# A change to a kernel

A Trainium2 kernel in raw Bass. Each change is traced through the code before it is run; then its result is given, and at the end why.

## The inputs

From the reference program:

~~~python
kernel_name = 'mk_conv_attn_hybrid_d2_conv_nchw128_r4_524494'
~~~

The reference program's inputs, by name, type and shape:

~~~text
x: float32 [8, 32, 16, 16]
L0_conv_w_off: float32 [18, 32, 3, 3]
L0_conv_b_off: float32 [18]
L0_conv_w_dcn: float32 [32, 32, 3, 3]
L1_attn_v_matrix: float32 [4, 8, 1, 32, 32]
L1_attn_q_matrix: float32 [4, 8, 1, 32, 32]
L1_ffn_gate_w: float32 [16, 32]
L1_ffn_gate_b: float32 [16]
L1_ffn_weight1: float32 [16, 33, 128]
L1_ffn_weight2: float32 [16, 129, 32]
~~~

## The kernel

This version passes the check below. Parts that the changes do not touch are left out, as marked.

~~~python
from contextlib import ExitStack
import numpy as np
import concourse.bass as bass
from concourse import mybir
F32 = mybir.dt.float32
ACT = mybir.ActivationFunctionType
ALU = mybir.AluOpType
AX = mybir.AxisListType
B, C, H, W = 8, 32, 16, 16
T = H * W
TAPS, KS = 9, 3
LAYERS, HEADS = 4, 8
E, HID, TOPK = 16, 128, 8
EPS = 1e-5
P = 128
GB = P // C
G = B // GB
PAIRS = GB // 2
BR = 4
BLOCKS = H // BR
BP = BR * W
UNITS = PAIRS * BLOCKS
WR = P // W
DENSE_ROWS = (0, WR)
LOCAL_ROWS = tuple(min(max(BR * j - 2, 0), H - WR) for j in range(BLOCKS))
NW = len(LOCAL_ROWS)
OC = 2 * TAPS
HATS = {"local": 4, "dense": 2}
RING = 3
# ... lines 30 to 54 left out
FIRST = ("identity", "pick_offsets")
def build(nc, ap):
# ... lines 57 to 59 left out
    with ExitStack() as ctx:
        def sb(name, shape):
            return ctx.enter_context(nc.sbuf_tensor(name, shape, F32))
        def sem(name):
            return ctx.enter_context(nc.semaphore(name))
        table = sb("table", [P, all_w])
        at = {}
# ... lines 67 to 70 left out
        ident = at["identity"]
        same_image3 = at["same_image"].rearrange("p (b c) -> p b c", b=GB)
# ... lines 73 to 78 left out
        v_t = sb("v_t", [P, LAYERS, 2, C])
        gate_w = sb("gate_w", [P, G, P])
        gate_c = sb("gate_c", [P, G, P])
# ... lines 82 to 98 left out
        is_far = ctx.enter_context(nc.sbuf_tensor("is_far", [1, 1], mybir.dt.int32))
        hat_y = sb("hat_y", [P, G, UNITS * TAPS * H])
        hat_x = sb("hat_x", [P, G, UNITS * TAPS * W])
        hats = sb("hats", [P, 2 * TAPS * T])
        wts = sb("wts", [P, 2, BLOCKS * TAPS * 2 * P])
        samp = sb("samp", [P, 2, 2, T])
        samp8 = sb("samp8", [P, T])
# ... lines 106 to 108 left out
        ln_r = sb("ln_r", [P, 2, G, GB])
        ln_rep = sb("ln_rep", [P, 2, E, G, GB])
        z_t = [[sb(f"z_t{n}_{g}", [P, 2, P]) for g in range(G)] for n in range(2)]
        z = [sb(f"z{g}", [P, T]) for g in range(G)]
        gram = [sb(f"gram{g}", [P, P]) for g in range(G)]
        qg = [sb(f"qg{g}", [P, HEADS * C]) for g in range(G)]
        step = [sb(f"step{g}", [P, P]) for g in range(G)]
        step_c = [sb(f"step_c{g}", [P, P]) for g in range(G)]
        ga = [sb(f"ga{g}", [P, P]) for g in range(G)]
        x2 = [sb(f"x2_{g}", [P, T]) for g in range(G)]
        raw = sb("raw", [P, T])
        logit = sb("logit", [P, T])
        logit_r = sb("logit_r", [P, T])
        top = sb("top", [P, TOPK])
        neg_max = sb("neg_max", [P, 2])
# ... lines 124 to 127 left out
        route_t = sb("route_t", [P, 2, P])
        pool_d = sb("pool_d", [P, GB, G * E])
        pool_e = sb("pool_e", [P, E, B])
        hid_d = sb("hid_d", [P, 4, 4 * 5 * B])
        ex_d = sb("ex_d", [P, B, C])
        y = [sb(f"y{g}", [P, T]) for g in range(G)]
        bank = [ctx.enter_context(nc.psum_tensor(f"bank{i}", [P, 512], F32)) for i in range(8)]
        ring = bank[:RING]
        smp_ps = [bank[3], bank[4]]
        s8_ps = bank[5]
        conv_ps = bank[6]
        tok_ps = [bank[7], bank[6]]
        ch_ps = [bank[3], bank[2]]
        chain_ps = [bank[0], bank[1]]
        raw_ps = bank[0]
        scale_ps = bank[1]
        route_ps = [bank[1], bank[5]]
        pool_ps = bank[4]
        y_ps = [bank[3], bank[2]]
        warm_ps = bank[7]
        s = {n: sem(n) for n in (
            "x0_in", "x1_in", "tab0_in", "tab1_in", "woff_in", "wk_in", "qv_in", "ffn_in",
            "warm_set", "hid_set", "eps_set", "pad_set", "gn_var", "gn_std", "pad_done", "gn_done", "off_mm", "off_done", "gnt_mm",
            "gnt_done", "offt_mm", "offt_done", "dist_x", "abs_x", "hat_x", "dist_y", "abs_y", "hat_y", "near_n",
            "near_mm", "near_done", "prod", "tr_bank", "evac", "smp_mm", "smp0_done", "smp1_done",
            "s8_done", "conv_mm", "co_mm", "x1_done",
            "gate_mm", "gate_done", "raw_mm", "raw_done", "recip_done", "scale_rep", "scale_mm", "logit_done", "top_done", "prob_done", "route_done", "rt_mm", "rt_done",
            "pl_mm", "pl_done", "sp_mm", "sp_done", "hid_mm", "hid_done", "ex_mm", "ex_done",
            "y_mm", "y_done", "y1_done", "out_done", "vector_op", "act_table")}
        for n in ("ln_mm", "ln_sq", "ln_var", "ln_std", "zt_done", "z_tr", "z_done", "gram_mm", "gram_done",
                  "qg_mm", "qg_done", "step_mm", "step_done", "comp_done", "ga_mm", "ga_done",
                  "move_mm", "move_done", "next_mm", "att_mm", "x2_done"):
            s[n] = [sem(f"{n}{g}") for g in range(G)]
        block = ctx.enter_context(nc.Block())
        def windows(mode, j):
            return (j,) if mode == "local" else (0, NW - 1)
        def hats_of(mode, u):
            size = TAPS * P * len(windows(mode, 0))
            at_u = u % HATS[mode] * size
            return hats[:, at_u:at_u + size]
        def banks(mode, n, j):
            nw = len(windows(mode, 0))
            return n * TAPS * nw * BLOCKS // 4 + -(-TAPS * nw * (j + 1) // 4)
        PN = G * PAIRS
        U = PN * BLOCKS
        @block.sync
        def _(sp):
# ... lines 175 to 181 left out
            sp.dma_start(q_t[:], ap["q_t"]).then_inc(s["qv_in"], 16)
            sp.dma_start(v_t[:], ap["v_t"]).then_inc(s["qv_in"], 16)
            sp.dma_start(gate_w[:], ap["gate_w"]).then_inc(s["ffn_in"], 16)
            sp.dma_start(gate_b[:], ap["gate_b"]).then_inc(s["ffn_in"], 16)
            sp.dma_start(w1[:], ap["w1"]).then_inc(s["ffn_in"], 16)
# ... lines 187 to 192 left out
        FFN_IN = 16 * 6
        PARTS = ((0, (0,)), (0, (1,)), (1, (0, 1)))
        def part_of(buf, k):
            g, pairs = PARTS[k]
            size = BLOCKS * TAPS * W
            return buf[:, g, pairs[0] * size:(pairs[-1] + 1) * size]
        def distance_x(eng, k):
            g, pairs = PARTS[k]
            n = len(pairs) * BLOCKS
            o = off_t[:, g, pairs[0] * BLOCKS * TAPS:(pairs[-1] + 1) * BLOCKS * TAPS, 1]
            eng.tensor_tensor(
                part_of(hat_x, k).rearrange("p (u n) -> p u n", u=n).rearrange("p u (k q) -> p u k q", k=TAPS),
                at["dx_base"].rearrange("p (k q) -> p k q", k=TAPS).unsqueeze(1).broadcast_to([P, n, TAPS, W]),
                o.rearrange("p (u k) -> p u k", k=TAPS).unsqueeze(3).broadcast_to([P, n, TAPS, W]),
                ALU.add).then_inc(s["dist_x"], 1)
        def distance_y(eng, k):
            g, pairs = PARTS[k]
            n = len(pairs)
            o = off_t[:, g, pairs[0] * BLOCKS * TAPS:(pairs[-1] + 1) * BLOCKS * TAPS, 0]
            eng.tensor_tensor(
                part_of(hat_y, k).rearrange("p (r n) -> p r n", r=n).rearrange("p r (u q) -> p r u q", q=H),
                at["dy_base"].rearrange("p (u q) -> p u q", q=H).unsqueeze(1).broadcast_to([P, n, BLOCKS * TAPS, H]),
                o.rearrange("p (r u) -> p r u", r=n).unsqueeze(3).broadcast_to([P, n, BLOCKS * TAPS, H]),
                ALU.add).then_inc(s["dist_y"], 1)
# ... lines 217 to 231 left out
        def _(dve):
            count = [0]
            def link(ins):
                count[0] += 1
                ins.then_inc(s["vector_op"], 1)
                dve.wait_ge(s["vector_op"], count[0])
            def issue(ins):
                count[0] += 1
                ins.then_inc(s["vector_op"], 1)
                return count[0]
            def group_norm(g):
                dve.wait_ge(s["x0_in"] if g == 0 else s["x1_in"], 16)
                link(dve.bn_stats(gn_stats[:, g, :], x_in[g][:]))
                r = gn_r
                dve.bn_aggr(gn_mv[:, g, :], gn_stats[:, g, :]).then_inc(s["gn_var"], 1)
                dve.wait_ge(s["gn_std"], g + 1)
                link(dve.reciprocal(r[:, g, 4:5], r[:, g, 1:2]))
                dve.wait_ge(s["pad_set"], g + 1)
                dve.tensor_scalar(gn_pad[g][:, 1:H + 1, 1:W + 1], x_in[g][:].rearrange("p (h w) -> p h w", h=H),
                                  gn_mv[:, g, 0:1], r[:, g, 4:5], ALU.subtract, ALU.mult).then_inc(s["pad_done"], 1)
            def largest(g):
                dve.wait_ge(s["off_done"], g + 1)
                link(dve.tensor_reduce(near_max[:, g:g + 1], off[g][:], AX.X, ALU.max, apply_absolute_value=True))
            def count_near():
                dve.tensor_scalar(near_max[:], near_max[:], 1.0, 0.0, ALU.is_le, ALU.add,
                                  accum_out=near_n[:]).then_inc(s["near_n"], 1)
            def decide():
                dve.wait_ge(s["near_mm"], 1)
                dve.tensor_scalar(is_far[:], bank[6][0:1, 0:1], float(G * GB * TAPS), None,
                                  ALU.is_lt).then_inc(s["near_done"], 1)
            def hat(buf, k, absd, done):
                dve.wait_ge(s[absd], k + 1)
                d = part_of(buf, k)
                dve.tensor_scalar(d, d, 1.0, 1.0, ALU.min, ALU.subtract).then_inc(s[done], 1)
            def product(mode, u):
                nr, g, v = WR if mode == "local" else H, u // UNITS, u % UNITS
                if u in (0, BLOCKS, UNITS):
                    part = (0, BLOCKS, UNITS).index(u)
                    dve.wait_ge(s["hat_x"], part + 1)
                    dve.wait_ge(s["hat_y"], part + 1)
                old = u - HATS[mode]
                if old >= 0:
                    dve.wait_ge(s["tr_bank"], banks(mode, old // BLOCKS, old % BLOCKS))
                r0 = LOCAL_ROWS[v % BLOCKS] if mode == "local" else 0
                hy = hat_y[:, g, v * TAPS * H:(v + 1) * TAPS * H].rearrange("p (k q) -> p k q", k=TAPS)[:, :, r0:r0 + nr]
                hx = hat_x[:, g, v * TAPS * W:(v + 1) * TAPS * W].rearrange("p (k q) -> p k q", k=TAPS)
                out = hats_of(mode, u).rearrange("p (k m) -> p k m", k=TAPS).rearrange("p k (r q) -> p k r q", q=W)
                for taps in ((slice(0, 4), slice(4, TAPS)) if u == 0 else (slice(0, TAPS),)):
                    n = taps.stop - taps.start
                    dve.tensor_tensor(out[:, taps], hy[:, taps].unsqueeze(3).broadcast_to([P, n, nr, W]),
                                      hx[:, taps].unsqueeze(2).broadcast_to([P, n, nr, W]),
                                      ALU.mult).then_inc(s["prod"], 1)
            def sampled(n):
                dve.wait_ge(s["smp_mm"], n + 1)
                if n >= 1:
                    dve.wait_ge(s["conv_mm"], n)
                dve.tensor_copy(samp[:, 0].rearrange("p k t -> p (k t)"), smp_ps[0][:]).then_inc(s["smp0_done"], 1)
            def x1_sum(g):
                dve.wait_ge(s["co_mm"], g + 1)
                dve.tensor_tensor(x1[g][:], conv_ps[:, 0:T], x_in[g][:], ALU.add).then_inc(s["x1_done"], 1)
            def convolve(mode):
                for u in range(U):
                    product(mode, u)
                    n, j = divmod(u, BLOCKS)
                    if j == 2 and n >= 1:
                        sampled(n - 1)
                    if u == 2:
                        hat(hat_x, 1, "abs_x", "hat_x")
                    if u == 3:
                        hat(hat_y, 1, "abs_y", "hat_y")
                    if u == BLOCKS + 1:
                        hat(hat_x, 2, "abs_x", "hat_x")
                    if u == BLOCKS + 3:
                        hat(hat_y, 2, "abs_y", "hat_y")
                    if u == UNITS + 3:
                        x1_sum(0)
                    if u == UNITS + 6:
                        ln_variance(0, 0)
                    if u == UNITS + 7:
                        ln_scale(0)
                gram_copy(0)
                sampled(PN - 1)
                x1_sum(G - 1)
            seg = lambda a: a.rearrange("p (s c) -> p s c", c=C)
            def ln_variance(n, g):
                st = lambda k: ln_s[:, n, k, g, :]
                dve.wait_ge(s["ln_sq"][g], n + 1)
                dve.tensor_reduce(st(1), seg(ln_sq[g][:]), AX.X, ALU.add).then_inc(s["ln_var"][g], 1)
            def ln_scale(g):
                st = lambda k: ln_s[:, 0, k, g, :]
                dve.wait_ge(s["ln_std"][g], 1)
                link(dve.reciprocal(st(6), st(3)))
                dve.tensor_tensor(seg(z_t[0][g][:].rearrange("p h q -> p (h q)")), seg(tok_ps[g][:, 0:T]),
                                  st(6).unsqueeze(2).broadcast_to([P, 2 * GB, C]), ALU.mult).then_inc(s["zt_done"][g], 1)
            def token_scale(g):
                dve.wait_ge(s["ln_std"][g], 2)
                dve.reciprocal(ln_r[:, :, g, :], ln_s[:, 1, 3, g, :].rearrange("p (h b) -> p h b", h=2)).then_inc(s["recip_done"], 1)
                dve.wait_ge(s["recip_done"], g + 1)
                for h in range(2):
                    dve.tensor_copy(ln_rep[:, h, :, g, :], ln_r[:, h, g, :].unsqueeze(1).broadcast_to([P, E, GB])).then_inc(s["scale_rep"], 1)
                dve.tensor_tensor(z_t[1][g][:].rearrange("p h (b c) -> p h b c", b=GB),
                                  tok_ps[g][:, 0:T].rearrange("p (h b c) -> p h b c", h=2, b=GB),
                                  ln_r[:, :, g, :].unsqueeze(3).broadcast_to([P, 2, GB, C]),
                                  ALU.mult).then_inc(s["zt_done"][g], 1)
            def gram_copy(g):
                dve.wait_ge(s["gram_mm"][g], 1)
                dve.tensor_copy(gram[g][:], tok_ps[g][:, 2 * P:3 * P]).then_inc(s["gram_done"][g], 1)
            def chain_step(l, g):
                dve.wait_ge(s["step_mm"][g], l + 1)
                dve.scalar_tensor_tensor(out=step[g][:].rearrange("p (b c) -> p b c", b=GB),
                                         in0=chain_ps[g][:, T:T + C].unsqueeze(1).broadcast_to([P, GB, C]),
                                         scalar=1.0 / (T * HEADS), in1=same_image3, op0=ALU.mult,
                                         op1=ALU.mult).then_inc(s["step_done"][g], 1)
                if l < LAYERS - 1:
                    dve.tensor_scalar(step_c[g][:].rearrange("p (b c) -> p b c", b=GB),
                                      chain_ps[g][:, T:T + C].unsqueeze(1).broadcast_to([P, GB, C]),
                                      1.0 / (T * HEADS), None, ALU.mult).then_inc(s["comp_done"][g], 1)
            def chain_gram(l, g):
                dve.wait_ge(s["ga_mm"][g], l + 1)
                dve.tensor_tensor(ga[g][:], chain_ps[g][:, T + C:T + C + P], at["same_image"],
                                  ALU.mult).then_inc(s["ga_done"][g], 1)
            def x2_sum(g):
                dve.wait_ge(s["att_mm"][g], 1)
                dve.tensor_tensor(x2[g][:], ch_ps[g][:, 0:T], x1[g][:], ALU.add).then_inc(s["x2_done"][g], 1)
            def experts():
                dve.wait_ge(s["scale_mm"], 1)
                dve.wait_ge(s["raw_done"], 1)
                dve.tensor_tensor(logit[:], scale_ps[:, 0:T], raw[:], ALU.mult).then_inc(s["logit_done"], 1)
                dve.wait_ge(s["logit_done"], 1)
                dve.max(top[:], logit[:]).then_inc(s["top_done"], 1)
                dve.wait_ge(s["top_done"], 1)
                link(dve.tensor_scalar(neg_max[:, 0:1], top[:, 0:1], gate_b[:, 0:1], -1.0, ALU.add, ALU.mult))
                dve.tensor_scalar(neg_max[:, 1:2], neg_max[:, 0:1], gate_b[:, 0:1], None, ALU.add).then_inc(s["top_done"], 1)
                link(dve.match_replace(logit_r[:], top[:], logit[:], -3.0e38))
                issue(dve.tensor_tensor(chosen[:], logit[:], logit_r[:], ALU.not_equal))
                dve.wait_ge(s["prob_done"], 1)
                link(dve.reciprocal(prob_s[:, 1:2], prob_s[:, 0:1]))
                for h in range(2):
                    q = slice(h * P, (h + 1) * P)
                    dve.scalar_tensor_tensor(out=route[:, q], in0=prob[:, q], scalar=prob_s[:, 1:2], in1=chosen[:, q],
                                             op0=ALU.mult, op1=ALU.mult).then_inc(s["route_done"], 1)
                dve.wait_ge(s["pl_mm"], 1)
                dve.tensor_tensor(pool_d[:], pool_ps[:, 0:G * E].unsqueeze(1).broadcast_to([P, GB, G * E]), same_image3,
                                  ALU.mult).then_inc(s["pl_done"], 1)
                dve.wait_ge(s["sp_mm"], 1)
                dve.tensor_tensor(pool_e[:].rearrange("p e (g b) -> p g e b", g=G),
                                  bank[5][:, 0:P].rearrange("p (b g e) -> p g e b", b=GB, g=G),
                                  at["quarter_expert"].unsqueeze(1).unsqueeze(3).broadcast_to([P, G, E, GB]),
                                  ALU.mult).then_inc(s["sp_done"], 1)
                dve.wait_ge(s["ex_mm"], 1)
                for g in range(G):
                    b = slice(g * GB, (g + 1) * GB)
                    dve.tensor_tensor(ex_d[:, b], bank[7][:, 0:C].unsqueeze(1).broadcast_to([P, GB, C]),
                                      at["own_image"][:, b].unsqueeze(2).broadcast_to([P, GB, C]),
                                      ALU.mult).then_inc(s["ex_done"], 1)
                dve.wait_ge(s["y_mm"], 1)
                dve.tensor_copy(y[0][:], y_ps[0][:, 0:T]).then_inc(s["y_done"], 1)
# ... lines 389 to 405 left out
            with dve.If(far_flag):
                convolve("dense")
            count[0] = links
            with dve.Else():
                convolve("local")
            chain_step(0, 0)
            ln_variance(0, 1)
            chain_gram(0, 0)
            ln_scale(1)
            gram_copy(1)
            for l in range(1, LAYERS):
                chain_step(l, 0)
                if l < LAYERS - 1:
                    chain_gram(l, 0)
                chain_step(l - 1, 1)
                chain_gram(l - 1, 1)
            x2_sum(0)
            ln_variance(1, 0)
            chain_step(LAYERS - 1, 1)
            token_scale(0)
            x2_sum(1)
            ln_variance(1, 1)
            token_scale(1)
# ... lines 429 to 431 left out
        def _(act):
# ... lines 433 to 435 left out
            def group_norm(g):
                act.wait_ge(s["gn_var"], g + 1)
                act.activation(gn_r[:, g, 1:2], gn_mv[:, g, 1:2], ACT.Sqrt, bias=eps[:, 0:1]).then_inc(s["gn_std"], 1)
            def contiguous(g):
                act.wait_ge(s["pad_done"], g + 1)
                act.copy(gn[g][:].rearrange("p (h w) -> p h w", h=H),
                         gn_pad[g][:, 1:H + 1, 1:W + 1]).then_inc(s["gn_done"], 1)
            def offsets(g):
                act.wait_ge(s["off_mm"], g + 1)
                if g == 0:
                    act.wait_ge(s["woff_in"], 32)
                act.activation(off[g][:], bank[g][0:GB * OC, 0:T], ACT.Identity,
                               bias=b_off[0:GB * OC, 0:1]).then_inc(s["off_done"], 1)
            def windows_t(g):
                act.wait_ge(s["gnt_mm"], g + 1)
                act.copy(gn_t[g][:].rearrange("p w q -> p (w q)"), bank[2 + g][:]).then_inc(s["gnt_done"], 1)
            def magnitude(buf, k, dist, absd):
                act.wait_ge(s[dist], k + 1)
                d = part_of(buf, k)
                act.activation(d, d, ACT.Abs).then_inc(s[absd], 1)
            def sampled(n):
                act.wait_ge(s["smp_mm"], n + 1)
                if n >= 1:
                    act.wait_ge(s["conv_mm"], n)
                act.copy(samp[:, 1].rearrange("p k t -> p (k t)"), smp_ps[1][:]).then_inc(s["smp1_done"], 1)
                g, pr = divmod(n, PAIRS)
                if pr == PAIRS - 1:
                    if g:
                        act.wait_ge(s["co_mm"], g)
                    act.copy(samp8[:], s8_ps[:, 0:T]).then_inc(s["s8_done"], 1)
            def convolve(mode):
                nw = len(windows(mode, 0))
                per = TAPS * BLOCKS * nw // 4
                for n in range(PN):
                    if n >= 2:
                        act.wait_ge(s["smp_mm"], n - 1)
                    for i in range(per):
                        if n >= 1 and i == 2 * TAPS * nw // 4:
                            sampled(n - 1)
                        if n == PN - 1 and i == TAPS * nw // 4:
                            ln_square(0, 0)
                        if n == PN - 1 and i == 3 * TAPS * nw // 4:
                            ln_root(0, 0)
                        if n == 0 and i == 3 * TAPS * nw // 4:
                            magnitude(hat_x, 2, "dist_x", "abs_x")
                        if n == 1 and i == 2 * TAPS * nw // 4:
                            magnitude(hat_y, 2, "dist_y", "abs_y")
                        f = n * per + i
                        act.wait_ge(s["tr_bank"], f + 1)
                        act.copy(wts[:, n % 2, 512 * i:512 * i + 512], ring[f % RING][:]).then_inc(s["evac"], 1)
                sampled(PN - 1)
            def ln_square(n, g):
                act.wait_ge(s["ln_mm"][g], n + 1)
                act.activation(ln_sq[g][:], tok_ps[g][:, 0:T], ACT.Square).then_inc(s["ln_sq"][g], 1)
            def ln_root(n, g):
                act.wait_ge(s["ln_var"][g], n + 1)
                act.activation(ln_s[:, n, 3, g, :], ln_s[:, n, 1, g, :], ACT.Sqrt, bias=eps[:, 0:1],
                               scale=1.0 / C).then_inc(s["ln_std"][g], 1)
            def z_copy(g):
                act.wait_ge(s["z_tr"][g], 1)
                act.copy(z[g][:], ch_ps[g][:, 0:T]).then_inc(s["z_done"][g], 1)
            def chain_heads(l, g):
                act.wait_ge(s["qg_mm"][g], l + 1)
                act.copy(qg[g][:], chain_ps[g][:, 0:T]).then_inc(s["qg_done"][g], 1)
            def chain_next(l, g):
                act.wait_ge(s["next_mm"][g], l + 1)
                act.copy(gram[g][:], chain_ps[g][:, T + C:T + C + P]).then_inc(s["gram_done"][g], 1)
            def chain_move(l, g):
                act.wait_ge(s["move_mm"][g], l + 1)
                act.copy(z[g][:], ch_ps[g][:, 0:T]).then_inc(s["move_done"][g], 1)
            def gate_center():
                act.wait_ge(s["gate_mm"], 1)
                act.copy(gate_c[:].rearrange("p g n -> p (g n)"), bank[4][:, 0:G * P]).then_inc(s["gate_done"], 1)
            for g in range(G):
                group_norm(g)
            for g in range(G):
                contiguous(g)
            offsets(0)
            magnitude(hat_x, 0, "dist_x", "abs_x")
# ... lines 515 to 520 left out
            act.wait_ge(s["offt_mm"], 2)
            act.copy(off_t[:, 1].rearrange("p u a -> p (u a)"), bank[5][:, 0:UNITS * OC]).then_inc(s["offt_done"], 1)
            act.wait_ge(s["near_done"], 1)
            far_flag = act.value_load(is_far[0:1, 0:1], min_val=0, max_val=1)
            with act.If(far_flag):
                convolve("dense")
            with act.Else():
                convolve("local")
            chain_heads(0, 0)
            z_copy(0)
            ln_square(0, 1)
            ln_root(0, 1)
            chain_next(0, 0)
            chain_move(0, 0)
            chain_heads(1, 0)
            chain_heads(0, 1)
            z_copy(1)
            gate_center()
            for l in range(1, LAYERS):
                if l < LAYERS - 1:
                    chain_next(l, 0)
                chain_next(l - 1, 1)
                if l < LAYERS - 1:
                    chain_move(l, 0)
                    chain_heads(l + 1, 0)
                chain_move(l - 1, 1)
                chain_heads(l, 1)
            ln_square(1, 0)
            ln_root(1, 0)
            ln_square(1, 1)
            act.wait_ge(s["raw_mm"], 1)
            act.copy(raw[:], raw_ps[:, 0:T]).then_inc(s["raw_done"], 1)
            ln_root(1, 1)
            act.wait_ge(s["act_table"], 1)
# ... lines 555 to 560 left out
            for h in range(2):
                act.wait_ge(s["rt_mm"], h + 1)
                act.copy(route_t[:, h, :], route_ps[h][:, 0:P]).then_inc(s["rt_done"], 1)
            act.wait_ge(s["hid_mm"], 1)
            act.wait_ge(s["hid_set"], 1)
            act.activation(hid_d[:].rearrange("p q (e n) -> p q e n", e=4)[:, :, :, 0:B],
                           bank[6][:, 0:P].rearrange("p (q e n) -> p q e n", q=4, e=4), ACT.Gelu).then_inc(s["hid_done"], 1)
            act.wait_ge(s["y_mm"], 2)
            act.copy(y[1][:], y_ps[1][:, 0:T]).then_inc(s["y1_done"], 1)
            act.wait_ge(s["y1_done"], 1)
            act.dma_start(ap["out"][1], y[1][:]).then_inc(s["out_done"], 16)
        @block.tensor
        def _(pe):
            def keep_busy(n):
                pe.wait_ge(s["warm_set"], 1)
                for _ in range(n):
                    pe.matmul(warm_ps[:, 0:T], warm[:, 0:P], warm[:], start=True, stop=True)
            def fill(n, out):
                for _ in range(n):
                    pe.matmul(out[:, 0:P], warm[:, 0:P], warm[:, 0:P], start=True, stop=True)
            def offsets(g, taps):
                pe.wait_ge(s["pad_done"], g + 1)
                if g == 0:
                    pe.wait_ge(s["woff_in"], 32)
                for t in taps:
                    dy, dx = divmod(t, KS)
                    mm = pe.matmul(bank[g][0:GB * OC, 0:T], w_off[:, t, :], gn_pad[g][:, dy:dy + H, dx:dx + W],
                                   start=(t == 0), stop=(t == TAPS - 1))
                if t == TAPS - 1:
                    mm.then_inc(s["off_mm"], 1)
            def windows_t(g):
                pe.wait_ge(s["gn_done"], g + 1)
                for w, r in enumerate(LOCAL_ROWS):
                    mm = pe.transpose(bank[2 + g][:, w * P:(w + 1) * P], gn[g][:, r * W:(r + WR) * W], ident)
                mm.then_inc(s["gnt_mm"], 1)
            def offsets_t(g):
                pe.wait_ge(s["off_done"], g + 1)
                if g == 0:
                    pe.wait_ge(s["tab0_in"], 16)
                out = bank[4 + g][:, 0:UNITS * OC].rearrange("p (r j c) -> p r j c", r=PAIRS, j=BLOCKS)
                pick = at["pick_offsets"][0:GB * OC].rearrange("p (r i c) -> p r i c", r=PAIRS, i=2)
                for j in range(BLOCKS):
                    for i in range(2):
                        mm = pe.matmul(out[i * BP:(i + 1) * BP, :, j, :], off[g][:, j * BP:(j + 1) * BP],
                                       pick[:, :, i, :], start=True, stop=True)
                mm.then_inc(s["offt_mm"], 1)
            def count_near():
                pe.wait_ge(s["tab1_in"], 16)
                pe.wait_ge(s["near_n"], 1)
                pe.matmul(bank[6][0:1, 0:1], near_n[:], at["row_channels"][0:GB * OC, :], start=True,
                          stop=True).then_inc(s["near_mm"], 1)
            def transposes(mode, u, half):
                n, j = divmod(u, BLOCKS)
                nw = len(windows(mode, 0))
                per = TAPS * BLOCKS * nw // 4
                pe.wait_ge(s["prod"], half + 1 if u == 0 else u + 2)
                for i in (range(4 * nw), range(4 * nw, TAPS * nw))[half]:
                    slot = j * TAPS * nw + i
                    f = n * per + slot // 4
                    if slot % 4 == 0 and f >= RING:
                        pe.wait_ge(s["evac"], f - RING + 1)
                    mm = pe.transpose(ring[f % RING][:, (slot % 4) * P:(slot % 4 + 1) * P],
                                      hats_of(mode, u)[:, i * P:(i + 1) * P], ident)
                    if slot % 4 == 3:
                        mm.then_inc(s["tr_bank"], 1)
            def sample(mode, u, i):
                n, j = divmod(u, BLOCKS)
                g, pr = divmod(n, PAIRS)
                nw = len(windows(mode, 0))
                if j == 0 and n:
                    pe.wait_ge(s[f"smp{i}_done"], n)
                if j == 0 and pr == 0 and g:
                    pe.wait_ge(s["s8_done"], g)
                pe.wait_ge(s["evac"], banks(mode, n, j))
                w = wts[:, n % 2, 0:BLOCKS * TAPS * nw * P].rearrange("q (j k m) -> q j k m", j=BLOCKS, k=TAPS)
                w = w.rearrange("q j k (h i p) -> q j k h i p", h=nw, i=2)
                b = 2 * pr + i
                for h, win in enumerate(windows(mode, j)):
                    lhs = gn_t[g][:, win, b * C:(b + 1) * C]
                    for jj in range(4):
                        pe.matmul(
                            smp_ps[i][jj * C:(jj + 1) * C, :].rearrange("p (k t) -> p k t", k=2)[:, :, j * BP:(j + 1) * BP],
                            lhs, w[:, j, jj:TAPS - 1:4, h, i, :], start=(h == 0), stop=(h == nw - 1),
                            tile_position=(0, jj * C))
                    mm = pe.matmul(s8_ps[b * C:(b + 1) * C, j * BP:(j + 1) * BP], lhs, w[:, j, TAPS - 1, h, i, :],
                                   start=(h == 0), stop=(h == nw - 1), tile_position=(0, b * C))
                if j == BLOCKS - 1 and i == 1:
                    mm.then_inc(s["smp_mm"], 1)
            def contract(n):
# ... lines 650 to 662 left out
                if pr == PAIRS - 1:
                    pe.wait_ge(s["s8_done"], g + 1)
                    pe.matmul(conv_ps[:, 0:T], w_k8[:], samp8[:], start=False, stop=True,
                              skip_group_check=True).then_inc(s["co_mm"], 1)
            def convolve(mode):
                pe.wait_ge(s["gnt_done"], G)
                for u in range(U):
                    transposes(mode, u, 0)
                    transposes(mode, u, 1)
                    if u > BLOCKS and u % BLOCKS == 2:
                        contract(u // BLOCKS - 1)
                    if u >= 2:
                        sample(mode, u - 2, 0)
                        sample(mode, u - 2, 1)
                    if u == UNITS + 3:
                        center(0, 0)
                for u in range(U - 2, U):
                    for i in range(2):
                        sample(mode, u, i)
                    if u == U - 2:
                        gram_start(0)
                pe.wait_ge(s["qv_in"], 32)
                chain_heads(0, 0)
                contract(PN - 1)
            def center(n, g):
                src = (x1, x2)[n]
                if n == 0:
                    pe.wait_ge(s["x1_done"], g + 1)
                else:
                    pe.wait_ge(s["x2_done"][g], 1)
                for h in range(2):
                    mm = pe.matmul(tok_ps[g][:, h * P:(h + 1) * P], src[g][:, h * P:(h + 1) * P], at["center"],
                                   start=True, stop=True)
                mm.then_inc(s["ln_mm"][g], 1)
            def gram_start(g):
                pe.wait_ge(s["zt_done"][g], 1)
                for b in range(GB):
                    q = slice(b * C, (b + 1) * C)
                    for h in range(2):
                        for r in range(4):
                            mm = pe.matmul(tok_ps[g][r * C:(r + 1) * C, 2 * P + b * C:2 * P + (b + 1) * C], z_t[0][g][:, h, q],
                                           z_t[0][g][:, h, q], start=(h == 0), stop=(h == 1), tile_position=(0, r * C),
                                           skip_group_check=True)
                mm.then_inc(s["gram_mm"][g], 1)
            def z_back(g):
                pe.wait_ge(s["zt_done"][g], 1)
                for h in range(2):
                    mm = pe.transpose(ch_ps[g][:, h * P:(h + 1) * P], z_t[0][g][:, h, :], ident)
                mm.then_inc(s["z_tr"][g], 1)
            def chain_heads(l, g):
                pe.wait_ge(s["gram_done"][g], l + 1)
                for b in range(GB):
                    for r in range(4):
                        rows = slice(r * C, (r + 1) * C)
                        mm = pe.matmul(chain_ps[g][rows, b * 2 * C:(b + 1) * 2 * C], gram[g][rows, b * C:(b + 1) * C],
                                       q_t[rows, l, :], start=True, stop=True, tile_position=(r * C, r * C),
                                       skip_group_check=True)
                mm.then_inc(s["qg_mm"][g], 1)
            def chain_part(l, g):
                pe.wait_ge(s["qg_done"][g], l + 1)
                pe.matmul(chain_ps[g][:, T:T + C], ident, at["step_identity"], start=True, stop=False, skip_group_check=True)
                for half in range(2):
                    for b in range(GB):
                        at_b = b * 2 * C + half * C
                        mm = pe.matmul(chain_ps[g][b * C:(b + 1) * C, T:T + C], qg[g][:, at_b:at_b + C], v_t[:, l, half, :],
                                       start=False, stop=(half == 1), tile_position=(0, b * C), skip_group_check=True)
                mm.then_inc(s["step_mm"][g], 1)
            def chain_gram(l, g):
                pe.wait_ge(s["step_done"][g], l + 1)
                if l < LAYERS - 1:
                    pe.wait_ge(s["comp_done"][g], l + 1)
                pe.matmul(chain_ps[g][:, T + C:T + C + P], gram[g][:], step[g][:], start=True,
                          stop=True).then_inc(s["ga_mm"][g], 1)
            def chain_next(l, g):
                pe.wait_ge(s["ga_done"][g], l + 1)
                pe.matmul(chain_ps[g][:, T + C:T + C + P], step_c[g][:], ga[g][:],
                          start=True, stop=True).then_inc(s["next_mm"][g], 1)
            def chain_move(l, g):
                pe.wait_ge(s["step_done"][g], l + 1)
                if l:
                    pe.wait_ge(s["move_done"][g], l)
                else:
                    pe.wait_ge(s["z_done"][g], 1)
                pe.matmul(ch_ps[g][:, 0:T], step[g][:], z[g][:], start=True, stop=True).then_inc(s["move_mm"][g], 1)
            def attend(g):
                pe.wait_ge(s["step_done"][g], LAYERS)
                pe.wait_ge(s["move_done"][g], LAYERS - 1)
                pe.matmul(ch_ps[g][:, 0:T], step[g][:], z[g][:], start=True, stop=True).then_inc(s["att_mm"][g], 1)
            def gate_center():
                pe.wait_ge(s["ffn_in"], FFN_IN)
                for g in range(G):
                    mm = pe.matmul(bank[4][:, g * P:(g + 1) * P], at["center"], gate_w[:, g, :], start=True, stop=True)
                mm.then_inc(s["gate_mm"], 1)
            def gate(g):
                if g == 0:
                    pe.wait_ge(s["gate_done"], 1)
                mm = pe.matmul(raw_ps[:, 0:T], gate_c[:, g, :], x2[g][:], start=(g == 0), stop=(g == G - 1))
                if g == G - 1:
                    mm.then_inc(s["raw_mm"], 1)
            def experts():
                pe.wait_ge(s["scale_rep"], 2 * G)
                for h in range(2):
                    mm = pe.transpose(scale_ps[:, h * P:(h + 1) * P], ln_rep[:, h].rearrange("p e g b -> p (e g b)"), ident)
                mm.then_inc(s["scale_mm"], 1)
                for g in range(G):
                    pe.matmul(y_ps[g][:, 0:T], ident, x2[g][:], start=True, stop=False, skip_group_check=True)
                fill(8, bank[4])
                for h in range(2):
                    pe.wait_ge(s["route_done"], h + 1)
                    pe.transpose(route_ps[h][:, 0:P], route[:, h * P:(h + 1) * P], ident).then_inc(s["rt_mm"], 1)
                pe.matmul(bank[6][:, 0:P], b1[:], at["expert_columns"][0:E, :], start=True, stop=False,
                          skip_group_check=True)
                pe.wait_ge(s["rt_done"], 2)
# ... lines 776 to 803 left out
                for g in range(G):
                    pe.wait_ge(s["ex_done"], g + 1)
                    pe.matmul(y_ps[g][:, 0:T], ex_d[:, g * GB:(g + 1) * GB, :].rearrange("p b o -> p (b o)"), route[:],
                              start=False, stop=True, skip_group_check=True).then_inc(s["y_mm"], 1)
            keep_busy(5)
            offsets(0, range(TAPS))
# ... lines 810 to 820 left out
                convolve("dense")
            with pe.Else():
                convolve("local")
            z_back(0)
            chain_part(0, 0)
            center(0, 1)
            chain_gram(0, 0)
            chain_move(0, 0)
            chain_next(0, 0)
            gram_start(1)
            chain_heads(1, 0)
            chain_heads(0, 1)
            z_back(1)
            chain_part(1, 0)
            gate_center()
            for l in range(1, LAYERS):
                if l < LAYERS - 1:
                    chain_gram(l, 0)
                chain_part(l - 1, 1)
                if l < LAYERS - 1:
                    chain_next(l, 0)
                    chain_move(l, 0)
                else:
                    attend(0)
                chain_gram(l - 1, 1)
                if l < LAYERS - 1:
                    chain_heads(l + 1, 0)
                chain_move(l - 1, 1)
                chain_next(l - 1, 1)
                if l < LAYERS - 1:
                    chain_part(l + 1, 0)
                chain_heads(l, 1)
            center(1, 0)
            chain_part(LAYERS - 1, 1)
            gate(0)
            attend(1)
            center(1, 1)
            gate(1)
            experts()
def kernel(x, L0_conv_w_off, L0_conv_b_off, L0_conv_w_dcn, L1_attn_v_matrix, L1_attn_q_matrix,
           L1_ffn_gate_w, L1_ffn_gate_b, L1_ffn_weight1, L1_ffn_weight2):
# ... lines 862 to 874 left out
    a["b_off"][:GB * OC, 0] = np.tile(np.asarray(L0_conv_b_off), GB)
# ... lines 876 to 897 left out
    ap = {n: nc.dram_tensor("in_" + n, v.shape, F32, kind="ExternalInput").ap() for n, v in a.items()}
    ap["out"] = nc.dram_tensor("out", (G, P, T), F32, kind="ExternalOutput").ap()
# ... lines 900 to 903 left out
~~~

## The check

Each version is built for the chip and then run in the instruction-level simulator with its race detector on. The run must end, and the outputs must be finite and agree with the reference within bounds. A version can fail by a data race, a semaphore race, a deadlock, NaN or inf, wrong values, a read of memory that it has not written, or a refusal by the build. The simulator fills memory that was never written with NaN and refuses most reads of bytes that still belong to an earlier tile. The race detector takes semaphore waits and drains, with what follows from them, as order. Queue order serves between TensorE's matmuls and transposes, except in the row-tile case below; on another engine it does not order a compute instruction's write after an earlier compute instruction's read, whatever the distance. It also counts as data races, when nothing orders them, two engines on one PSUM bank and 32-partition quadrant, reads included; two matmuls from different row tiles of one tiling mode into one bank and quadrant; and two Pool instructions in which different Q7 cores both read or both write the same 16 partitions, the cores being counted from each operand's start partition. A wait on an engine's compute instruction covers its earlier compute instructions. Most reads of SBUF or PSUM bytes last written under another tensor's name are refused, padding included.

## Change 1, to the kernel above

~~~diff
--- before.py
+++ after.py
@@ -112,9 +112,8 @@
         z = [sb(f"z{g}", [P, T]) for g in range(G)]
         gram = [sb(f"gram{g}", [P, P]) for g in range(G)]
         qg = [sb(f"qg{g}", [P, HEADS * C]) for g in range(G)]
-        step = [sb(f"step{g}", [P, P]) for g in range(G)]
-        step_c = [sb(f"step_c{g}", [P, P]) for g in range(G)]
-        ga = [sb(f"ga{g}", [P, P]) for g in range(G)]
+        step = [sb(f"step{g}", [P, C]) for g in range(G)]
+        ga = [sb(f"ga{g}", [P, C]) for g in range(G)]
         x2 = [sb(f"x2_{g}", [P, T]) for g in range(G)]
         raw = sb("raw", [P, T])
         logit = sb("logit", [P, T])
@@ -131,7 +130,9 @@
         hid_d = sb("hid_d", [P, 4, 4 * 5 * B])
         ex_d = sb("ex_d", [P, B, C])
         y = [sb(f"y{g}", [P, T]) for g in range(G)]
-        bank = [ctx.enter_context(nc.psum_tensor(f"bank{i}", [P, 512], F32)) for i in range(8)]
+        banks03 = ctx.enter_context(nc.psum_tensor("banks03", [P, 4, 512], F32))
+        bank = [banks03[:, i] for i in range(4)]
+        bank += [ctx.enter_context(nc.psum_tensor(f"bank{i}", [P, 512], F32)) for i in range(4, 8)]
         ring = bank[:RING]
         smp_ps = [bank[3], bank[4]]
         s8_ps = bank[5]
@@ -139,6 +140,8 @@
         tok_ps = [bank[7], bank[6]]
         ch_ps = [bank[3], bank[2]]
         chain_ps = [bank[0], bank[1]]
+        step_ps = [bank[4], bank[5]]
+        next_ps = [banks03[:, :, 512 - (2 - g) * C:512 - (1 - g) * C] for g in range(G)]
         raw_ps = bank[0]
         scale_ps = bank[1]
         route_ps = [bank[1], bank[5]]
@@ -155,7 +158,7 @@
             "pl_mm", "pl_done", "sp_mm", "sp_done", "hid_mm", "hid_done", "ex_mm", "ex_done",
             "y_mm", "y_done", "y1_done", "out_done", "vector_op", "act_table")}
         for n in ("ln_mm", "ln_sq", "ln_var", "ln_std", "zt_done", "z_tr", "z_done", "gram_mm", "gram_done",
-                  "qg_mm", "qg_done", "step_mm", "step_done", "comp_done", "ga_mm", "ga_done",
+                  "qg_mm", "qg_done", "step_mm", "step_done", "ga_mm", "ga_done",
                   "move_mm", "move_done", "next_mm", "att_mm", "x2_done"):
             s[n] = [sem(f"{n}{g}") for g in range(G)]
         block = ctx.enter_context(nc.Block())
@@ -338,18 +341,11 @@
                 dve.tensor_copy(gram[g][:], tok_ps[g][:, 2 * P:3 * P]).then_inc(s["gram_done"][g], 1)
             def chain_step(l, g):
                 dve.wait_ge(s["step_mm"][g], l + 1)
-                dve.scalar_tensor_tensor(out=step[g][:].rearrange("p (b c) -> p b c", b=GB),
-                                         in0=chain_ps[g][:, T:T + C].unsqueeze(1).broadcast_to([P, GB, C]),
-                                         scalar=1.0 / (T * HEADS), in1=same_image3, op0=ALU.mult,
-                                         op1=ALU.mult).then_inc(s["step_done"][g], 1)
-                if l < LAYERS - 1:
-                    dve.tensor_scalar(step_c[g][:].rearrange("p (b c) -> p b c", b=GB),
-                                      chain_ps[g][:, T:T + C].unsqueeze(1).broadcast_to([P, GB, C]),
-                                      1.0 / (T * HEADS), None, ALU.mult).then_inc(s["comp_done"][g], 1)
+                dve.tensor_scalar(step[g][:], step_ps[g][:, 0:C], 1.0 / (T * HEADS), None,
+                                  ALU.mult).then_inc(s["step_done"][g], 1)
             def chain_gram(l, g):
                 dve.wait_ge(s["ga_mm"][g], l + 1)
-                dve.tensor_tensor(ga[g][:], chain_ps[g][:, T + C:T + C + P], at["same_image"],
-                                  ALU.mult).then_inc(s["ga_done"][g], 1)
+                dve.tensor_copy(ga[g][:], step_ps[g][:, C:2 * C]).then_inc(s["ga_done"][g], 1)
             def x2_sum(g):
                 dve.wait_ge(s["att_mm"][g], 1)
                 dve.tensor_tensor(x2[g][:], ch_ps[g][:, 0:T], x1[g][:], ALU.add).then_inc(s["x2_done"][g], 1)
@@ -409,17 +405,20 @@
             with dve.Else():
                 convolve("local")
             chain_step(0, 0)
+            chain_gram(0, 0)
             ln_variance(0, 1)
-            chain_gram(0, 0)
             ln_scale(1)
             gram_copy(1)
+            chain_step(1, 0)
             for l in range(1, LAYERS):
-                chain_step(l, 0)
                 if l < LAYERS - 1:
                     chain_gram(l, 0)
                 chain_step(l - 1, 1)
+                if l == LAYERS - 1:
+                    x2_sum(0)
                 chain_gram(l - 1, 1)
-            x2_sum(0)
+                if l < LAYERS - 1:
+                    chain_step(l + 1, 0)
             ln_variance(1, 0)
             chain_step(LAYERS - 1, 1)
             token_scale(0)
@@ -499,13 +498,13 @@
                 act.copy(qg[g][:], chain_ps[g][:, 0:T]).then_inc(s["qg_done"][g], 1)
             def chain_next(l, g):
                 act.wait_ge(s["next_mm"][g], l + 1)
-                act.copy(gram[g][:], chain_ps[g][:, T + C:T + C + P]).then_inc(s["gram_done"][g], 1)
+                act.copy(gram[g][:].rearrange("p (b c) -> p b c", b=GB), next_ps[g]).then_inc(s["gram_done"][g], 1)
             def chain_move(l, g):
                 act.wait_ge(s["move_mm"][g], l + 1)
                 act.copy(z[g][:], ch_ps[g][:, 0:T]).then_inc(s["move_done"][g], 1)
             def gate_center():
                 act.wait_ge(s["gate_mm"], 1)
-                act.copy(gate_c[:].rearrange("p g n -> p (g n)"), bank[4][:, 0:G * P]).then_inc(s["gate_done"], 1)
+                act.copy(gate_c[:].rearrange("p g n -> p (g n)"), tok_ps[0][:, 0:G * P]).then_inc(s["gate_done"], 1)
             for g in range(G):
                 group_norm(g)
             for g in range(G):
@@ -529,23 +528,24 @@
             chain_heads(0, 0)
             z_copy(0)
             ln_square(0, 1)
+            chain_move(0, 0)
             ln_root(0, 1)
             chain_next(0, 0)
-            chain_move(0, 0)
             chain_heads(1, 0)
+            z_copy(1)
             chain_heads(0, 1)
-            z_copy(1)
             gate_center()
             for l in range(1, LAYERS):
                 if l < LAYERS - 1:
+                    chain_move(l, 0)
                     chain_next(l, 0)
+                chain_move(l - 1, 1)
+                if l < LAYERS - 1:
+                    chain_heads(l + 1, 0)
                 chain_next(l - 1, 1)
-                if l < LAYERS - 1:
-                    chain_move(l, 0)
-                    chain_heads(l + 1, 0)
-                chain_move(l - 1, 1)
+                if l == LAYERS - 1:
+                    ln_square(1, 0)
                 chain_heads(l, 1)
-            ln_square(1, 0)
             ln_root(1, 0)
             ln_square(1, 1)
             act.wait_ge(s["raw_mm"], 1)
@@ -719,39 +719,53 @@
                                        skip_group_check=True)
                 mm.then_inc(s["qg_mm"][g], 1)
             def chain_part(l, g):
+                for b in range(GB):
+                    rows = slice(b * C, (b + 1) * C)
+                    pe.matmul(step_ps[g][rows, 0:C], ident[rows, rows], at["step_identity"][rows, :], start=True, stop=False,
+                              tile_position=(b * C, b * C), skip_group_check=True)
                 pe.wait_ge(s["qg_done"][g], l + 1)
-                pe.matmul(chain_ps[g][:, T:T + C], ident, at["step_identity"], start=True, stop=False, skip_group_check=True)
                 for half in range(2):
                     for b in range(GB):
                         at_b = b * 2 * C + half * C
-                        mm = pe.matmul(chain_ps[g][b * C:(b + 1) * C, T:T + C], qg[g][:, at_b:at_b + C], v_t[:, l, half, :],
+                        mm = pe.matmul(step_ps[g][b * C:(b + 1) * C, 0:C], qg[g][:, at_b:at_b + C], v_t[:, l, half, :],
                                        start=False, stop=(half == 1), tile_position=(0, b * C), skip_group_check=True)
                 mm.then_inc(s["step_mm"][g], 1)
             def chain_gram(l, g):
                 pe.wait_ge(s["step_done"][g], l + 1)
-                if l < LAYERS - 1:
-                    pe.wait_ge(s["comp_done"][g], l + 1)
-                pe.matmul(chain_ps[g][:, T + C:T + C + P], gram[g][:], step[g][:], start=True,
-                          stop=True).then_inc(s["ga_mm"][g], 1)
+                for b in range(GB):
+                    rows = slice(b * C, (b + 1) * C)
+                    mm = pe.matmul(step_ps[g][rows, C:2 * C], gram[g][rows, rows], step[g][rows, :], start=True, stop=True,
+                                   tile_position=(b * C, b * C), skip_group_check=True)
+                mm.then_inc(s["ga_mm"][g], 1)
             def chain_next(l, g):
                 pe.wait_ge(s["ga_done"][g], l + 1)
-                pe.matmul(chain_ps[g][:, T + C:T + C + P], step_c[g][:], ga[g][:],
-                          start=True, stop=True).then_inc(s["next_mm"][g], 1)
+                for r in range(4):
+                    for b in range(GB):
+                        rows = slice(b * C, (b + 1) * C)
+                        mm = pe.matmul(next_ps[g][r * C:(r + 1) * C, b], step[g][rows, :], ga[g][rows, :], start=True,
+                                       stop=True, tile_position=(b * C, r * C), skip_group_check=True)
+                mm.then_inc(s["next_mm"][g], 1)
+            def move(g):
+                for b in range(GB):
+                    rows = slice(b * C, (b + 1) * C)
+                    mm = pe.matmul(ch_ps[g][rows, 0:T], step[g][rows, :], z[g][rows, :], start=True, stop=True,
+                                   tile_position=(b * C, b * C), skip_group_check=True)
+                return mm
             def chain_move(l, g):
                 pe.wait_ge(s["step_done"][g], l + 1)
                 if l:
                     pe.wait_ge(s["move_done"][g], l)
                 else:
                     pe.wait_ge(s["z_done"][g], 1)
-                pe.matmul(ch_ps[g][:, 0:T], step[g][:], z[g][:], start=True, stop=True).then_inc(s["move_mm"][g], 1)
+                move(g).then_inc(s["move_mm"][g], 1)
             def attend(g):
                 pe.wait_ge(s["step_done"][g], LAYERS)
                 pe.wait_ge(s["move_done"][g], LAYERS - 1)
-                pe.matmul(ch_ps[g][:, 0:T], step[g][:], z[g][:], start=True, stop=True).then_inc(s["att_mm"][g], 1)
+                move(g).then_inc(s["att_mm"][g], 1)
             def gate_center():
                 pe.wait_ge(s["ffn_in"], FFN_IN)
                 for g in range(G):
-                    mm = pe.matmul(bank[4][:, g * P:(g + 1) * P], at["center"], gate_w[:, g, :], start=True, stop=True)
+                    mm = pe.matmul(tok_ps[0][:, g * P:(g + 1) * P], at["center"], gate_w[:, g, :], start=True, stop=True)
                 mm.then_inc(s["gate_mm"], 1)
             def gate(g):
                 if g == 0:
@@ -827,32 +841,33 @@
             chain_gram(0, 0)
             chain_move(0, 0)
             chain_next(0, 0)
+            chain_heads(1, 0)
             gram_start(1)
-            chain_heads(1, 0)
-            chain_heads(0, 1)
             z_back(1)
             chain_part(1, 0)
+            chain_heads(0, 1)
             gate_center()
             for l in range(1, LAYERS):
                 if l < LAYERS - 1:
                     chain_gram(l, 0)
+                    chain_move(l, 0)
+                else:
+                    attend(0)
                 chain_part(l - 1, 1)
                 if l < LAYERS - 1:
                     chain_next(l, 0)
-                    chain_move(l, 0)
-                else:
-                    attend(0)
                 chain_gram(l - 1, 1)
+                chain_move(l - 1, 1)
                 if l < LAYERS - 1:
                     chain_heads(l + 1, 0)
-                chain_move(l - 1, 1)
                 chain_next(l - 1, 1)
                 if l < LAYERS - 1:
                     chain_part(l + 1, 0)
+                else:
+                    center(1, 0)
                 chain_heads(l, 1)
-            center(1, 0)
+            gate(0)
             chain_part(LAYERS - 1, 1)
-            gate(0)
             attend(1)
             center(1, 1)
             gate(1)
~~~

### Trace

1. The hunks, in order.
- Buffers: `step` and `ga` shrink to [128, 32]; `step_c` goes.
- PSUM: banks 0-3 become one tensor `banks03`, with `bank[0..3]` as slices of it.
- New views: `step_ps` = banks 4, 5. `next_ps[g]` = columns 448:480 (g=0) or 480:512 (g=1) of all of banks 0-3.
- Semaphores: `comp_done` goes.
- DVE: `chain_step` is one `tensor_scalar` from `step_ps` columns 0:32; `chain_gram` is a copy of columns 32:64; calls are reordered.
- ACT: `chain_next` reads `next_ps`; `gate_center` reads bank 7 instead of bank 4; calls are reordered.
- PE: `chain_part`, `chain_gram`, `chain_next`, `move` use 32x32 tiles, except the `qg` matmuls with K=128; calls are reordered.

2. Operand legality. `next_ps[0][r*C:(r+1)*C, b]` is [32, 32] inside bank b, so each matmul stays in one bank. Row tile b*C matches `step[g][rows, :]`, and column tile r*C matches the output partitions. The ACT read is [128, 4, 32] with dim 0 on partitions and later steps 512 and 1. The Trainium skill (Advanced Engine Details and Errata) allows one instruction to read several PSUM banks. Column ends 480 and 512 fit. No refusal is visible.

3. Do the values still agree? The old `step` was block diagonal, one 32x32 block per image; the new one stores the blocks stacked by partition. `chain_gram` multiplies gram block (b,b) by step block b. `chain_next` puts the product for image b in bank b, repeated in quadrants r=0..3. ACT copies bank b to gram columns b*32, which gives the replicated layout that `chain_heads` reads. `move` multiplies per image. The arithmetic closes.

4. Accumulation in `chain_part`. Four identity matmuls with `start=True` cover quadrant b of bank 4 or 5, columns 0:32. The `qg` matmuls then use `start=False` on the same columns. The later `start=True` of `chain_gram` at columns 32:64 clears bits only after `step_done`, when columns 0:32 are complete. The K=32 and K=128 matmuls are in different tiling modes, so the row-tile rule is not met there.

5. Does the early identity matmul overwrite something unread in bank 4? `chain_part(1,0)` comes after `chain_next(0,0)`, which waited `ga_done[0]` >= 1, and that DVE copy follows the step read. At l=2 and l=3 the same chain holds. For g=1, `chain_part(l-1,1)` follows `chain_next(l-2,1)`. The first use follows `contract(PN - 1)`; `contract` is partly left out, but its printed end waits `s8_done`, which ACT posts after its bank 4 copy. Closed.

6. Is `step[0]` rewritten under a PE reader now that `step_c` is gone? `chain_step(1,0)` waits `step_mm[0]` >= 2, posted by `chain_part(1,0)`, which is issued after `chain_move(0,0)` and `chain_next(0,0)`. A wait on a PE instruction covers earlier ones. Closed.

7. Who else uses banks 0-3 when `chain_next` writes all four? The owners are `chain_ps` = banks 0, 1 and `ch_ps` = banks 3, 2. PE order for the first trip:
`chain_gram(0,0)`, `chain_move(0,0)`, `chain_next(0,0)`.
`chain_move(0,0)` writes `ch_ps[0][rows, 0:T]`, bank 3, quadrants 0-3, and posts `move_mm[0]` = 1. ACT then does `act.copy(z[g][:], ch_ps[g][:, 0:T])`, reading bank 3 in every quadrant and posting `move_done[0]` = 1.
`chain_next(0,0)` has one wait, `pe.wait_ge(s["ga_done"][g], l + 1)`. Its b=3 matmuls write bank 3, columns 448:480, quadrants 0-3.

8. Does `ga_done[0]` >= 1 imply the ACT copy is finished? It comes from DVE's `chain_gram(0,0)`, which waits `ga_mm[0]` >= 1. That was posted by PE before `chain_move(0,0)` was issued. DVE before it has only `chain_step(0,0)`, waiting `step_mm[0]`. Neither waits on `move_mm` or `move_done`. PE's first wait on `move_done[0]` is in `chain_move(1,0)`, later. So the ACT read and the PE write of bank 3 have no order.

9. Can disjoint columns excuse it? The read is 0:256, the write 448:480. The Trainium skill (PSUM) says the collision is per bank and quadrant, disjoint columns included, and is an error. Before the change `chain_next` wrote bank 0 or 1 only, so this pair did not exist.

10. The two PE pieces also clash. `chain_move(0,0)` b=0 is row tile 0 into bank 3, quadrant 0; `chain_next(0,0)` b=3, r=0 is row tile 96 into bank 3, quadrant 0. Both are 32x32 tiles. Queue order does not serve across row tiles, and `ga_done` does not cover the move. This is a second unordered pair.

11. Middle trip, l=1. `chain_next(1,0)` again follows `chain_move(1,0)`, its own wait only `ga_done[0]` >= 2. `chain_move(0,1)` writes bank 2 after waiting `step_done[1]` >= 1 and `z_done[1]` >= 1, while ACT's `chain_next(1,0)` may be reading bank 2 within its four banks. Another open pair. By contrast `chain_heads(1,0)` waits `gram_done[0]` >= 2, which closes the first ACT `next_ps` read against `chain_heads(0,1)` and `z_back(1)`.

12. Deadlock. PE posts `ln_mm[1]` and `move_mm[0]` before waiting `ga_done[0]`. DVE now does `chain_gram(0,0)` before `ln_variance(0,1)`, needing only `ga_mm[0]`. At l=3 `attend(0)` needs `move_done[0]` >= 3, given by ACT at l=2, and DVE's `x2_sum(0)` follows. `center(1,0)` precedes `chain_heads(3,1)`, and ACT's `ln_square(1,0)` precedes its `chain_heads(3,1)`. No cycle appears.

13. Gate move. PE writes bank 7 in `gate_center` after `chain_heads(0,1)`. DVE's bank 7 reads for g=0 before that, `ln_scale(0)` and `gram_copy(0)`, are behind `gram_done[0]`. `center(1,0)` comes after ACT's bank 7 read, which precedes ACT's `chain_next(0,1)`; PE's `chain_heads(1,1)` waited on that. Closed.

14. Weighing. Banks are shared between `chain_next` and the move of the same layer, with no wait between them, on every schedule and in either branch. The first pair met is in layer 0, group 0, bank 3: ACT's `z` copy against PE's `chain_next`, with the row-tile pair beside it. The arithmetic and the progress of the semaphores hold, so the forecast is a data race.

Verdict before the run: it fails with a data race (chance of passing: 4 in 100).

### Result

The version failed with a data race.

~~~text
PsumBankConflict: PSUM bank conflict (core 0): PE WRITE(banks03) and the earlier PE WRITE(banks03) both use PSUM bank 3, partitions 0-31, and nothing orders them: the earlier instruction is PE instruction #442 and engine PE is only synchronized with PE instructions through #441. PSUM collision: two Tensor Engine matmuls from different row tiles (stationary operands at SBUF partitions 0 and 96, tiling mode 32x32) write the same PSUM bank quadrant (partitions 0-31 and 0-31) without ordering. The PE array runs different row tiles of one tiling mode concurrently; on trn2 this is NRT error 1004 (PSUM_COLLISION) at 4 or more fp32 columns per matmul and silently wrong sums at 1-2 columns.
Prior Instruction I-2173 :  PE Matmult wait:S[z_done0]>=1 out=[dt.float32@banks03_set+1536:[[2048, 32], [1, 256]]] in=[dt.float32@z0_set:[[256, 32], [1, 256]], dt.float32@step0_set:[[32, 32], [1, 32]]] start_tensor_calc=True stop_tensor_calc=True tile_size=(32, 32) tile_position=(0, 0) 
Current Instruction I-2181 :  PE Matmult out=[dt.float32@banks03_set+1984:[[2048, 32], [1, 32]]] in=[dt.float32@ga0_set+3072:[[32, 32], [1, 32]], dt.float32@step0_set+3072:[[32, 32], [1, 32]]] start_tensor_calc=True stop_tensor_calc=True tile_size=(32, 32) tile_position=(96, 0) 
~~~

## Trying a fix

Step 10 found it: I-2173 is `chain_move(0, 0)`, row tile 0; I-2181 is `chain_next(0, 0)`, row tile 96. Both write bank 3, partitions 0-31. Steps 8 and 11 need waits too, as does `chain_next(l, 1)` against `chain_heads(l + 2, 0)` and its ACT read in bank 0.

~~~diff
--- before.py
+++ after.py
@@ -740,4 +740,7 @@
             def chain_next(l, g):
                 pe.wait_ge(s["ga_done"][g], l + 1)
+                pe.wait_ge(s["move_done"][g], l + 1)
+                if g:
+                    pe.wait_ge(s["qg_done"][0], min(l + 3, LAYERS))
                 for r in range(4):
                     for b in range(GB):
@@ -758,4 +761,6 @@
                 else:
                     pe.wait_ge(s["z_done"][g], 1)
+                if g:
+                    pe.wait_ge(s["gram_done"][0], min(l + 3, LAYERS))
                 move(g).then_inc(s["move_mm"][g], 1)
             def attend(g):
~~~

`move_done` orders both the move and ACT's `z` copy before `chain_next`. `gram_done[0]` closes bank 2 before group 1's move, and `qg_done[0]` closes bank 0 before group 1's next. The counts reach 3 and then 4, and ACT posts each from PE work already issued, so no cycle appears. Gates, attends and banks 4 and 5 remain covered by printed waits. The remaining risk is an alias in left-out lines or a second fault hidden by the early stop. Chance of passing: 88 in 100.

The patched version passed the check.

The run confirms the patched version under the check; it was not run on a chip. The waits cure the fault, and the 32x32 tiles and four-bank output stay. Given up are the overlap of `chain_next` with the same layer's move and ACT's `z` copy, and the overlaps of group 1's move and next with group 0's accesses to banks 2 and 0. At l=2 the two waits under `if g:` repeat order that PE already has. No single wait was tested alone, so the bank 0 and bank 2 pairs rest on the printed lines. No further place to mend shows.

## Why change 1 failed

The deciding rule stands in the message and the Trainium skill's PSUM page: different row tiles of one tiling mode may not write one bank and quadrant unordered. Before the change the banks kept these lines apart: the move wrote bank 3 or 2, `chain_next` bank 0 or 1, and each was one full-array matmul.

A chip can be harmed: if `z_done` comes late, the move and `chain_next` can run together, giving error 1004 at these 256 and 32 columns. The timing was not run on a chip.

The trace in hindsight. The forecast of a data race was right, and step 10 decided it. Step 14 is false in "The first pair met is in layer 0, group 0, bank 3: ACT's `z` copy against PE's `chain_next`"; the message reports two PE matmuls.

The ACT pair of steps 7 to 9 and the bank 2 pair of step 11 follow from the printed waits but were not reported. The trace did not list the bank 0 pair, `chain_heads(2, 0)` and ACT's read of it against `chain_next(0, 1)`, and the same one layer later. The patched version orders all of these. Step 5 leaned on `contract`, partly left out, though the wait it used is printed.

To carry over. When a full-array matmul is split into row tiles and its output spread over several banks, list every other access to those banks and quadrants, row-tiled writes and other engines' reads alike, and check that each pair is ordered by a wait that traces to the completion of the earlier access itself, of a later compute instruction on its engine, or of work that waited for one of these, or, between two TensorE writes, by an explicit drain. Between two TensorE writes queue order serves, unless they come from different row tiles of one tiling mode and write one bank and quadrant.
